# A change to a kernel

A Trainium2 kernel in raw Bass. Each change is traced through the code before it is run; then its result is given, and at the end why.

## The inputs

From the reference program:

~~~python
kernel_name = 'mk_adj_preln_d4_adj_r2_c7b0a1'
~~~

The reference program's inputs, by name, type and shape:

~~~text
x: float32 [8, 1024, 128]
adj: int32 [8, 1024, 1024]
L0_gnn_Wq: float32 [128, 128]
L0_gnn_bq: float32 [128]
L0_gnn_Wk: float32 [128, 128]
L0_gnn_bk: float32 [128]
L0_gnn_Wv: float32 [128, 128]
L0_gnn_bv: float32 [128]
L0_gnn_Wo: float32 [128, 128]
L0_gnn_bo: float32 [128]
L0_gnn_gamma: float32 [128]
L0_gnn_beta: float32 [128]
L1_gnn_weight: float32 [3, 128, 128]
L1_gnn_w_ih: float32 [384, 128]
L1_gnn_w_hh: float32 [384, 128]
L1_gnn_b_ih: float32 [384]
L1_gnn_b_hh: float32 [384]
L2_gnn_W: float32 [256, 128]
L2_gnn_b: float32 [128]
L3_gnn_w_rel1: float32 [2, 128, 128]
L3_gnn_w_root1: float32 [128, 128]
L3_gnn_b1: float32 [128]
L3_gnn_w_rel2: float32 [2, 128, 128]
L3_gnn_w_root2: float32 [128, 128]
L3_gnn_b2: float32 [128]
~~~

## The kernel

This version passes the check below. Parts that the changes do not touch are left out, as marked.

~~~python
import concourse.bass as bass
from concourse import mybir
from contextlib import ExitStack
P = 128
BATCH, NODES, DIM = 8, 1024, 128
TILES = NODES // P
HEADS = 4
HEAD = DIM // HEADS
HALF = 512
HALVES = NODES // HALF
PER_HALF = HALF // P
LAYERS = 3
CONVS = 2
GATES = 3
# ... lines 15 to 21 stand in the diff
RINGS = {"a": 4, "b": 3}
STREAM_A = (
    [(("a_stats", 0), 3), (("a_norm", 0), 5), (("a_q",), 3), (("a_k",), 3), (("a_v",), 2)],
    [(("a_step", s), 2.7) for s in range(STEPS + 2)],
    [(("a_rinv",), 2), (("a_y",), 3), (("a_stats", 1), 4), (("a_ynorm",), 4), (("a_gain",), 5),
     (("a_stats", 2), 4), (("a_norm", 1), 5)]
    + [w for layer in range(LAYERS) for w in (
        [(("a_gather", layer, j), 3.5) for j in range(HALVES)]
# ... lines 30 to 38 stand in the diff
def weave(a, b):
    whole_a, whole_b = sum(w for _, w in a), sum(w for _, w in b)
    order, at_a, at_b, a, b = [], 0.0, 0.0, list(a), list(b)
    while a or b:
        if a and (not b or at_a * whole_b <= at_b * whole_a):
            stage, w = a.pop(0)
            at_a += w
        else:
            stage, w = b.pop(0)
            at_b += w
        order.append(stage)
    return order
# ... lines 51 to 57 stand in the diff
    if name == "a_gather":
        return ["u" + rest]
    if name == "a_gates":
# ... lines 61 to 66 stand in the diff
        return [f"rank_{t}_{j}" for t in range(TILES) for j in range(HALVES)]
    if name == "b_cgather":
        return ["cu" + rest]
    if name == "b_conv":
        return ["cy" + rest]
    return []
def turn_table(order):
    table = {}
    for stream in RINGS:
        names = [n for stage in order if stage[0].startswith(stream) for n in turns_of(stage)]
        table.update((name, (stream, i)) for i, name in enumerate(names))
    return table
def program(nc, A, out):
    f32, f16, bf16 = mybir.dt.float32, mybir.dt.float16, mybir.dt.bfloat16
    i32, f8 = mybir.dt.int32, mybir.dt.float8e4
# ... lines 82 to 86 left out
    with ctx:
        def sb(name, shape, dt):
            return ctx.enter_context(nc.sbuf_tensor(name, shape, dt))
        def sem(name):
            s = ctx.enter_context(nc.semaphore(name))
            sems.append(s)
            return s
        sems = []
        ident = sb("ident", [P, P], f32)
        ident16 = sb("ident16", [P, P], f16)
        upto = sb("upto", [P, P], f16)
        ones16 = sb("ones16", [P, P], f16)
# ... lines 99 to 112 left out
        ones_row = sb("ones_row", [P, NODES], f16)
        slotnum = sb("slotnum", [P, SLOTS + 1], f32)
        raw = sb("raw", [P, 2, NODES], i32)
        edge = sb("edge", [P, TILES, NODES], f16)
        barred = edge[:, :, :].rearrange("p t n -> p (t n)").bitcast(bf16)\
            .rearrange("p (t n) -> p t n", t=TILES)
        edge1 = sb("edge1", [P, TILES, NODES], u8)
        ahead1 = sb("ahead1", [P, TILES, NODES], u8)
# ... lines 121 to 123 left out
        ahT = sb("ahT", [P, NODES], f32)
        h = sb("h", [P, TILES, DIM], f32)
        hT = sb("hT", [P, NODES], f32)
        high = sb("high", [P, TILES, DIM], f16)
        low = sb("low", [P, TILES, DIM], f16)
        ahigh = sb("ahigh", [P, TILES, DIM], f16)
        alow = sb("alow", [P, TILES, DIM], f16)
        stats = [sb(f"stats_{w}", [P, TILES, 6], f32) for w in "ab"]
        meanvar = [sb(f"meanvar_{w}", [P, TILES, 2], f32) for w in "ab"]
        rstd = [sb(f"rstd_{w}", [P, TILES], f32) for w in "ab"]
        shift = [sb(f"shift_{w}", [P, TILES], f32) for w in "ab"]
        ignored = sb("ignored", [P, NODES], f16)
        stack = sb("stack", [P, 2, HEADS, NODES], f16)
        qs, ks = stack[:, 0, :, :], stack[:, 1, :, :]
        v = sb("v", [P, TILES, DIM], f32)
        masked = sb("masked", [P, 2, NODES], f32)
# ... lines 140 to 145 stand in the diff
        attU = sb("attU", [P, NODES], f32)
        rinv = sb("rinv", [P, STEPS], f32)
        rwide = sb("rwide", [P, TILES, HEADS, HEAD], f32)
        qk32 = [attU, rwide[:, :, :, :].rearrange("p a b c -> p (a b c)")]
        uT = sb("uT", [P, NODES], f32)
        auT = attU
        gates = stack[:, :, :, :].rearrange("p a b c -> p (a b c)").bitcast(f32)\
            .rearrange("p (g n) -> p g n", g=8)
        R, X, Z, N = range(4)
        elu = sb("elu", [P, 4, HALF], f32)
        edgeT = sb("edgeT", [P, TILES, NODES], f16)
        onehot = sb("onehot", [P, 2, NODES], f16)
        maxrank = sb("maxrank", [P, TILES, HALVES], f32)
        slots_f = sb("slots_f", [P, TILES], f32)
        slots_all = sb("slots_all", [P, TILES], f32)
        first_f = sb("first_f", [1, TILES], f32)
        extra_i = sb("extra_i", [1, TILES], i32)
        first_i = sb("first_i", [1, TILES], i32)
        outdeg = sb("outdeg", [P, TILES], f32)
        maxdeg = sb("maxdeg", [P, 1], f32)
# ... lines 166 to 171 stand in the diff
        PT = AB[:, 2:4, :]
        O = ctx.enter_context(nc.psum_tensor("O", [P, HALF], f32))
        G = ctx.enter_context(nc.psum_tensor("G", [P, RINGS["b"], HALF], f32))
        const_loaded = sem("const_loaded")
        ident_set = sem("ident_set")
        wgate_made = sem("wgate_made")
        x_loaded = sem("x_loaded")
        raw_loaded = [sem(f"raw_loaded{i}") for i in range(2)]
        edge_ready, edge1_ready, barred_ready = sem("edge_ready"), sem("edge1_ready"), sem("barred_ready")
        outdeg_ready = sem("outdeg_ready")
        maxdeg_ready = sem("maxdeg_ready")
        filled = {w: [sem(f"filled_{w}{i}") for i in range(n)] for w, n in RINGS.items()}
        drained = {w: [sem(f"drained_{w}{i}") for i in range(n)] for w, n in RINGS.items()}
        stats_ready = [sem(f"stats_ready_{w}") for w in "ab"]
        meanvar_ready = [sem(f"meanvar_ready_{w}") for w in "ab"]
        var_ready = [sem(f"var_ready_{w}") for w in "ab"]
        rstd_ready = [sem(f"rstd_ready_{w}") for w in "ab"]
        shift_ready = [sem(f"shift_ready_{w}") for w in "ab"]
        ah_ready = sem("ah_ready")
        ynorm_ready, gain_step, ax_ready = sem("ynorm_ready"), sem("gain_step"), sem("ax_ready")
        ahead1_ready = sem("ahead1_ready")
        h_ready = sem("h_ready")
        high_ready, low_ready = sem("high_ready"), sem("low_ready")
        ahigh_ready, alow_ready = sem("ahigh_ready"), sem("alow_ready")
# ... lines 196 to 202 stand in the diff
        summed, sum_kept = sem("summed"), sem("sum_kept")
        rwide_ready = sem("rwide_ready")
        att_ready = sem("att_ready")
        act_gate = sem("act_gate")
        dve_gate = sem("dve_gate")
        edgeT_ready, rank_ready, slots_summed, slots_known, table_ready = (
            sem("edgeT_ready"), sem("rank_ready"), sem("slots_summed"), sem("slots_known"), sem("table_ready"))
        limit_step, limited = sem("limit_step"), sem("limited")
        onehot_ready = sem("onehot_ready")
# ... lines 212 to 217 stand in the diff
        dve_small = sem("dve_small")
        with nc.Block() as block:
            LOADS = [(wq, A["wqT"]), (wk, A["wkT"]), (wv, A["wvT"]), (wo, A["woT"]), (wih, A["wihT"]),
                     (whh, A["whhT"]), (wmsgT, A["wmsgT"]), (wpool, A["wpool"]), (wroot, A["wroot"]),
                     (wrel, A["wrel"]), (cols, A["cols"]), (rows, A["rows"])]
            @block.sync
            def _(sp):
                for dst, src in LOADS:
                    sp.dma_start(dst[tuple([slice(None)] * len(dst.shape))], src).then_inc(const_loaded, 16)
            @block.gpsimd
            def _(pool):
# ... lines 229 to 231 left out
                nc.gpsimd.memset(ones16[:, :], 1.0)
# ... lines 233 to 237 left out
                for m in (ident, ident16):
                    nc.gpsimd.affine_select(out=m[:, :], in_=m[:, :], compare_op=ALU.not_equal, fill=1.0,
                                            base=0, pattern=[[-1, P]], channel_multiplier=1).then_inc(ident_set, 1)
                nc.gpsimd.affine_select(out=upto[:, :], in_=upto[:, :], compare_op=ALU.is_gt, fill=1.0,
# ... lines 242 to 249 left out
            def _(dve):
                dve.wait_ge(const_loaded, 16 * len(LOADS))
                nc.vector.tensor_scalar(cols[:, BQ:BQ + 1], cols[:, BQ:BQ + 1], HEAD ** -0.5, None, op0=ALU.mult)
# ... lines 253 to 261 left out
        def stages(block, ahead, graph):
            ORDER = [stage for part in range(len(STREAM_A)) for stage in weave(
                STREAM_A[part] if ahead is not None else [], STREAM_B[part] if graph is not None else [])]
            TURN = turn_table(ORDER)
            BANKS = {"a": AB, "b": G}
            def halves(j):
                return slice(j * HALF, (j + 1) * HALF), slice(j * PER_HALF, (j + 1) * PER_HALF)
# ... lines 269 to 274 left out
            def wait_filled(eng, name):
                bank, before, full, _ = place_of(name)
                eng.wait_ge(full, before + 1)
                return bank
            def wait_drained(eng, *names):
                for name in names:
                    _, before, _, empty = place_of(name)
                    eng.wait_ge(empty, before + 1)
            def is_drained(ins, name):
                ins.then_inc(place_of(name)[3], 1)
# ... lines 285 to 287 left out
            @block.sync
            def _(sp):
                if graph is not None:
                    sp.dma_start(edge1[:, :, :], ahead1[:, :, :]).then_inc(edge1_ready, 16)
                if ahead is not None:
                    sp.dma_start(ax[:, :, :], A["x"][bass.ds(ahead, 1), :, :]
                                 .rearrange("o (t p) c -> p (o t) c", p=P)).then_inc(x_loaded, 16)
                    def load_tile(t):
                        if t >= 2:
                            sp.wait_ge(ahead1_ready, t - 1)
                            sp.wait_ge(barred_ready, t - 1)
                        sp.dma_start(raw[:, t % 2, :], A["adj"][bass.ds(ahead, 1), t * P:(t + 1) * P, :]
# ... lines 300 to 311 stand in the diff
                    wait_drained(sp, *(f"cnat{CONVS - 1}_{j}" for j in range(HALVES)))
                    sp.dma_start(out[bass.ds(graph, 1), :, :].rearrange("o (t p) c -> p (o t) c", p=P),
                                 h[:, :, :]).then_inc(stored, 16)
                    sp.wait_ge(stored, 16)
            @block.gpsimd
            def _(pool):
                def rstd_of(w, n):
                    pool.wait_ge(meanvar_ready[w], TILES * (n + 1))
                    nc.gpsimd.tensor_scalar(rstd[w][:, :], meanvar[w][:, :, 1], EPS, None,
                                            op0=ALU.add).then_inc(var_ready[w], 1)
                    pool.wait_ge(var_ready[w], n + 1)
                    nc.gpsimd.tensor_tensor(rstd[w][:, :], rstd[w][:, :], minus_half[:, :],
# ... lines 324 to 333 left out
                for stage in ORDER:
                    if stage[0] == "b_stats":
# ... lines 336 to 344 left out
                    elif stage == ("b_rank",):
# ... lines 346 to 349 left out
            def _(act):
                def affine(w, n, dst, src, func, done):
                    act.wait_ge(shift_ready[w], n + 1)
                    for t in range(TILES):
                        nc.scalar.activation(dst[:, t, :], src[:, t, :], func, scale=rstd[w][:, t:t + 1],
                                             bias=shift[w][:, t:t + 1]).then_inc(done, 1)
                def to_T(name, dst):
                    for j in range(HALVES):
                        bank = wait_filled(act, f"{name}_{j}")
                        is_drained(nc.scalar.activation(dst[:, halves(j)[0]], bank, ACT.Copy), f"{name}_{j}")
                def a_norm(n):
# ... lines 361 to 364 left out
                    to_T(f"ahT{n}", ahT)
                def a_part(i):
                    for j in range(HALVES):
                        act.wait_ge(qk32_ready, HALVES * i + j + 1)
                        nc.scalar.activation(parts[i][0][:, halves(j)[0]], qk32[i][:, halves(j)[0]],
                                             ACT.Copy).then_inc(part_high, 1)
                def a_step(s):
                    if s < STEPS:
                        act.wait_ge(masked_ready, s + 1)
                        if s >= 2:
                            act.wait_ge(turned[1], s - 1)
                        nc.scalar.activation(prob[:, s % 2, :], masked[:, s % 2, :], ACT.Exp, scale=-1.0,
                                             bias=negmax[:, s:s + 1], accum_out=rowsum[:, s:s + 1])\
                            .then_inc(probs_ready, 1)
                    if 1 <= s <= STEPS:
                        for j in range(2):
                            act.wait_ge(turned[j], s)
                            if s > RING:
                                act.wait_ge(summed, (s - 1 - RING) // HEADS + 1)
                            nc.scalar.activation(probT[:, (s - 1) % RING, j * PER_HALF:(j + 1) * PER_HALF, :],
                                                 in_tiles(PT[:, j, :]), ACT.Copy).then_inc(probT_ready[j], 1)
                def a_outdeg(t):
                    act.wait_ge(edge_ready, t + 1)
                    if t:
                        act.wait_ge(outdeg_ready, t)
                    nc.scalar.activation(ignored[:, :], edge[:, t, :], ACT.Copy,
                                         accum_out=outdeg[:, t:t + 1]).then_inc(outdeg_ready, 1)
                def b_norm(n):
                    affine(1, n, h, x, ACT.Relu, h_ready)
                    act.wait_ge(h_ready, TILES * (n + 1))
                    nc.scalar.activation(high[:, :, :], h[:, :, :], ACT.Copy).then_inc(high_ready, 1)
                    to_T(f"hT{n}", hT)
                def a_gather(layer, j):
                    bank = wait_filled(act, f"u{layer}_{j}")
                    is_drained(nc.scalar.activation(auT[:, halves(j)[0]], bank, ACT.Copy), f"u{layer}_{j}")
                def a_gates(layer, j):
                    g = 4 * j
                    for name, place, func, b_ in (("r", R, ACT.Tanh, 0), ("hn", X, ACT.Identity, 2),
                                                  ("z", Z, ACT.Tanh, 1)):
                        bank = wait_filled(act, f"{name}{layer}_{j}")
                        is_drained(nc.scalar.activation(gates[:, g + place, :], bank, func, scale=0.5,
                                                        bias=half_b[:, b_:b_ + 1]), f"{name}{layer}_{j}")
                    wait_drained(act, f"in{layer}_{j}")
                    nc.scalar.activation(gates[:, g + N, :], gates[:, g + X, :], ACT.Tanh,
                                         bias=cols[:, BIH + 2:BIH + 3]).then_inc(act_gate, 1)
                def outdeg_tiles(layer, j):
                    k, n = layer * HALVES + j, LAYERS * HALVES
                    return range(TILES * k // n, TILES * (k + 1) // n)
                def high_of(dst, name, done):
                    for j in range(HALVES):
                        nc.scalar.activation(dst[:, halves(j)[1], :], in_tiles(wait_filled(act, f"{name}_{j}")),
                                             ACT.Copy).then_inc(done, 1)
                def a_edgeT():
                    if graph is not None:
                        act.wait_ge(pool_done, 1)
# ... lines 420 to 425 stand in the diff
                for stage in ORDER:
                    name, args = stage[0], stage[1:]
                    if name == "a_norm":
                        a_norm(*args)
                    elif name in ("a_q", "a_k"):
                        a_part("qk".index(name[2]))
                    elif name == "a_step":
                        a_step(*args)
                    elif name == "a_ynorm":
                        affine(0, 1, ah, ah, ACT.Identity, ynorm_ready)
                    elif name == "a_gather":
                        a_gather(*args)
                        for t in outdeg_tiles(*args):
                            a_outdeg(t)
                    elif name == "a_gates":
                        a_gates(*args)
                    elif name == "a_natural" and args[0] < LAYERS - 1:
                        high_of(ahigh, f"nat{args[0]}", ahigh_ready)
                    elif name == "a_edgeT":
# ... lines 445 to 450 stand in the diff
                        high_of(high, f"cnat{args[0]}", high_ready)
            @block.tensor
            def _(pe):
                def fill(name):
                    bank, before, _, empty = place_of(name)
                    if before:
                        pe.wait_ge(empty, before)
                    return bank
                def is_full(ins, name):
                    ins.then_inc(place_of(name)[2], 1)
                def turn_half(name, j, src):
                    bank = fill(name)
                    for t in range(PER_HALF):
                        last = nc.tensor.transpose(bank[:, t * P:(t + 1) * P], src(j * PER_HALF + t), ident[:, :])
                    is_full(last, name)
                def in_T(src):
                    return lambda t: src[:, t * P:(t + 1) * P]
                def gather(name, j, parts, mask):
                    bank = fill(name)
                    for t in range(TILES):
                        for k, part in enumerate(parts):
                            last = nc.tensor.matmul(bank, part[:, t, :], mask[:, t, halves(j)[0]],
                                                    start=(t == 0 and k == 0),
                                                    stop=(t == TILES - 1 and k == 1))
                    is_full(last, name)
                def a_norm(n):
                    for j in range(HALVES):
                        pe.wait_ge(ah_ready, TILES * n + PER_HALF * (j + 1))
                        turn_half(f"ahT{n}_{j}", j, lambda t: ah[:, t, :])
                def a_part(name, w):
                    for j in range(HALVES):
                        wait_drained(pe, f"ahT0_{j}")
                        bank = fill(f"{name}_{j}")
                        is_full(nc.tensor.matmul(bank, w[:, :], ahT[:, halves(j)[0]], start=True, stop=True),
                                f"{name}_{j}")
                def a_v():
                    for j in range(HALVES):
                        bank = fill(f"v_{j}")
                        for t in range(PER_HALF):
                            last = nc.tensor.matmul(bank[:, t * P:(t + 1) * P], in_T(ahT)(j * PER_HALF + t), wv[:, :],
                                                    start=True, stop=True)
# ... lines 492 to 499 stand in the diff
                        pe.wait_ge(masked_ready, s)
                    for j in range(HALVES):
                        last = nc.tensor.matmul(S[:, halves(j)[0]], qs[:, hd, t * P:(t + 1) * P],
                                                ks[:, hd, halves(j)[0]], start=True, stop=True)
                    last.then_inc(scores_ready, 1)
                def turn_probs(s):
                    pe.wait_ge(probs_ready, s + 1)
                    for j in range(2):
                        if s:
                            pe.wait_ge(probT_ready[j], s)
                        else:
                            pe.wait_ge(drained["a"][2 + j], used_before(("a_step", 0), "a", 2 + j))
                        for t in range(PER_HALF):
                            m = j * PER_HALF + t
                            last = nc.tensor.transpose(PT[:, j, t * P:(t + 1) * P],
                                                       prob[:, s % 2, m * P:(m + 1) * P], ident[:, :])
                        last.then_inc(turned[j], 1)
                def weigh(t):
# ... lines 518 to 521 left out
                    for j in range(2):
                        pe.wait_ge(probT_ready[j], HEADS * (t + 1))
                    for m in range(TILES):
                        for hd in range(HEADS):
                            last = nc.tensor.matmul(O[HEAD * hd:HEAD * (hd + 1), 0:P],
                                                    v[:, m, HEAD * hd:HEAD * (hd + 1)],
                                                    probT[:, (t * HEADS + hd) % RING, m, :],
                                                    start=(m == 0), stop=(m == TILES - 1))
                    last.then_inc(summed, 1)
                def a_step(s):
# ... lines 532 to 535 left out
                    if s > HEADS and s % HEADS == 1:
                        weigh(s // HEADS - 1)
                def a_rinv():
# ... lines 539 to 542 left out
                    for j in range(HALVES):
                        turn_half(f"rinvT_{j}", j, lambda t: rwide[:, t, :, :].rearrange("p a b -> p (a b)"))
                def a_y():
                    for j in range(HALVES):
                        pe.wait_ge(att_ready, j + 1)
                        bank = fill(f"y_{j}")
                        for t in range(PER_HALF):
                            last = nc.tensor.matmul(bank[:, t * P:(t + 1) * P], in_T(attU)(j * PER_HALF + t), wo[:, :],
                                                    start=True, stop=True)
                        is_full(last, f"y_{j}")
                def b_norm(n):
                    for j in range(HALVES):
                        pe.wait_ge(h_ready, TILES * n + PER_HALF * (j + 1))
                        turn_half(f"hT{n}_{j}", j, lambda t: h[:, t, :])
                def a_gather(layer, j):
# ... lines 558 to 560 left out
                    else:
                        wait_drained(pe, f"nat{layer - 1}_0", f"nat{layer - 1}_1")
                    gather(f"u{layer}_{j}", j, (ahigh, alow), edge)
                def a_gates(layer, j):
                    half = halves(j)[0]
# ... lines 566 to 568 left out
                    def gate(name, g, *sides):
                        bank = fill(f"{name}{layer}_{j}")
                        for k, (w, src) in enumerate(sides):
                            last = nc.tensor.matmul(bank, w[:, g * DIM:(g + 1) * DIM], src[:, half],
                                                    start=(k == 0), stop=(k == len(sides) - 1))
                        is_full(last, f"{name}{layer}_{j}")
# ... lines 575 to 579 left out
                def a_natural(layer):
                    for j in range(HALVES):
                        pe.wait_ge(dve_gate, (layer * HALVES + j + 1) * 4)
                        turn_half(f"nat{layer}_{j}", j, in_T(ahT))
                def a_edgeT():
                    pe.wait_ge(limited, 1)
                    for t in range(TILES):
                        bank = fill(f"edgeT_{t}").bitcast(f16)
                        for n in range(TILES):
                            last = nc.tensor.transpose(bank[:, n * P:(n + 1) * P], edge[:, n, t * P:(t + 1) * P],
                                                       ident16[:, :])
                        is_full(last, f"edgeT_{t}")
                def b_rank():
                    for t in range(TILES):
                        for j in range(HALVES):
                            bank = fill(f"rank_{t}_{j}")
                            is_full(nc.tensor.matmul(bank, upto[:, :], edgeT[:, t, halves(j)[0]],
# ... lines 597 to 600 left out
                def b_slot(i):
# ... lines 602 to 604 left out
                    for j in range(HALVES):
                        name = f"slot{i}_{j}"
                        is_full(pick(fill(name), i // FIXED, halves(j)[0], onehot[:, i % 2, :]), name)
                def b_extra():
                    for bank in range(HALVES):
                        pe.wait_ge(drained["b"][bank], used_before(("b_extra",), "b", bank))
                    pe.wait_ge(table_ready, 2)
                    for t in range(TILES):
                        extra = pe.value_load(extra_i[0:1, t:t + 1], min_val=0, max_val=SLOTS - FIXED)
                        first = pe.value_load(first_i[0:1, t:t + 1], min_val=0, max_val=(SLOTS - FIXED) * TILES)
                        with pe.If(extra > 0):
                            with pe.Fori(0, extra) as k:
                                pe.wait_ge(extra_ready, first + (k + 1))
                                for j in range(HALVES):
                                    pick(G[:, j, :], t, halves(j)[0], onehot[:, 0, :]).then_inc(picked[j], 1)
                    for j in range(HALVES):
                        pe.wait_ge(pooled[j], first + (extra + 1))
                def b_pool():
                    pe.wait_ge(pool_done, 1)
                    wait_drained(pe, "hT0_0", "hT0_1")
                    for j in range(HALVES):
                        bank = fill(f"pool_{j}")
                        for t in range(PER_HALF):
                            o, n = bank[:, t * P:(t + 1) * P], j * PER_HALF + t
                            nc.tensor.matmul(o, in_T(hT)(n), wpool[:, 0, :], start=True, stop=False)
                            last = nc.tensor.matmul(o, in_T(uT)(n), wpool[:, 1, :], start=False, stop=True)
# ... lines 631 to 642 stand in the diff
                    else:
                        wait_drained(pe, f"cnat{c - 1}_0", f"cnat{c - 1}_1")
                    gather(f"cu{c}_{j}", j, (high, low), edge1[:, :, :].bitcast(f8))
                def b_conv(c, j):
                    if c == 0:
                        wait_drained(pe, f"hT1_{j}")
                    wait_drained(pe, f"cu{c}_{j}")
                    bank, half = fill(f"cy{c}_{j}"), halves(j)[0]
                    nc.tensor.matmul(bank, wroot[:, c, :], hT[:, half], start=True, stop=False)
                    is_full(nc.tensor.matmul(bank, wrel[:, c, :], uT[:, half], start=False, stop=True), f"cy{c}_{j}")
                def b_cnatural(c):
                    for j in range(HALVES):
                        pe.wait_ge(elu_dve, (c * HALVES + j) * 2 + 2)
                        turn_half(f"cnat{c}_{j}", j, in_T(hT))
                for stage in ORDER:
# ... lines 658 to 676 left out
                    elif name == "a_natural":
                        a_natural(*args)
                    elif name == "a_edgeT":
                        a_edgeT()
                    elif name == "b_norm":
                        b_norm(*args)
                    elif name == "b_rank":
                        b_rank()
                    elif name == "b_slot":
                        b_slot(*args)
                    elif name == "b_extra":
                        b_extra()
                    elif name == "b_pool":
# ... lines 690 to 695 stand in the diff
                        b_conv(*args)
                    elif name == "b_cnatural":
                        b_cnatural(*args)
            @block.vector
            def _(dve):
                small = [0]
                def link(ins):
                    small[0] += 1
                    ins.then_inc(dve_small, 1)
                    dve.wait_ge(dve_small, small[0])
                def mean_and_var(w, n, src):
# ... lines 707 to 715 left out
                def add_row(name, dst, row):
                    for j in range(HALVES):
                        bank = wait_filled(dve, f"{name}_{j}")
                        is_drained(nc.vector.tensor_tensor(
                            dst[:, halves(j)[1], :], in_tiles(bank),
                            rows[:, row:row + 1, :].to_broadcast([P, PER_HALF, DIM]), op=ALU.add), f"{name}_{j}")
# ... lines 722 to 727 left out
                def a_part(i):
                    for j in range(HALVES):
                        half, name = halves(j)[0], f"{'qk'[i]}_{j}"
                        nc.vector.tensor_scalar(qk32[i][:, half], wait_filled(dve, name), (HEAD ** -0.5, 1.0)[i],
# ... lines 732 to 734 left out
                        is_drained(nc.vector.tensor_tensor(parts[i][1][:, half], qk32[i][:, half], parts[i][0][:, half],
                                                           op=ALU.subtract), name)
                def a_step(s):
                    if s < STEPS:
                        dve.wait_ge(scores_ready, s + 1)
                        dve.wait_ge(barred_ready, s // HEADS + 1)
                        if s >= 2:
                            dve.wait_ge(probs_ready, s - 1)
                        nc.vector.tensor_tensor_reduce(out=masked[:, s % 2, :], in0=S[:, :],
                                                       in1=barred[:, s // HEADS, :], scale=-1.0, scalar=3.0e38,
                                                       op0=ALU.add, op1=ALU.min,
                                                       accum_out=negmax[:, s:s + 1]).then_inc(masked_ready, 1)
                    if s > HEADS and s % HEADS == 2:
                        keep_sum(s // HEADS - 1)
                    if s >= HEADS and s % HEADS == 0:
                        t = s // HEADS - 1
# ... lines 751 to 755 left out
                def a_rinv():
                    keep_sum(TILES - 1)
                    dve.wait_ge(probs_ready, STEPS)
                    link(nc.vector.reciprocal(rinv[:, :], rowsum[:, :]))
                    nc.vector.tensor_copy(rwide[:, :, :, :].rearrange("p a b c -> p (a b) c"),
                                          rinv[:, :].unsqueeze(2).to_broadcast([P, STEPS, HEAD])).then_inc(rwide_ready, 1)
                    dve.wait_ge(sum_kept, TILES)
                    for j in range(HALVES):
                        half, name = halves(j)[0], f"rinvT_{j}"
# ... lines 765 to 768 left out
                def a_gain():
                    dve.wait_ge(ynorm_ready, TILES)
                    for src, row, op in ((ah, GAMMA, ALU.mult), (ah, BETA, ALU.add)):
                        link(nc.vector.tensor_tensor(ah[:, :, :], src[:, :, :],
                                                     rows[:, row:row + 1, :].to_broadcast([P, TILES, DIM]), op=op))
                    link(nc.vector.tensor_tensor(ax[:, :, :], ax[:, :, :], ah[:, :, :], op=ALU.add))
# ... lines 775 to 782 left out
                def b_norm(n):
# ... lines 784 to 787 left out
                def a_gates(layer, j):
                    g, half, step = 4 * j, halves(j)[0], (layer * HALVES + j) * 4
# ... lines 790 to 793 left out
                    is_drained(nc.vector.tensor_tensor(gates[:, g + X, :], gates[:, g + X, :],
# ... lines 795 to 805 left out
                def low_of(dst, highs, name, high_is, high_count):
                    for j in range(HALVES):
                        bank, tiles = in_tiles(wait_filled(dve, f"{name}_{j}")), halves(j)[1]
                        dve.wait_ge(high_is, high_count + j)
                        is_drained(nc.vector.tensor_tensor(dst[:, tiles, :], bank, highs[:, tiles, :],
                                                           op=ALU.subtract), f"{name}_{j}")
                def add_to(dst, src, name):
                    for j in range(HALVES):
                        bank, tiles = in_tiles(wait_filled(dve, f"{name}_{j}")), halves(j)[1]
                        is_drained(nc.vector.tensor_tensor(dst[:, tiles, :], src[:, tiles, :], bank, op=ALU.add),
                                   f"{name}_{j}")
                    wait_drained(dve, f"{name}_0", f"{name}_1")
                def a_limit():
                    last = f"u{LAYERS - 1}"
                    wait_filled(dve, f"{last}_0")
                    wait_filled(dve, f"{last}_1")
# ... lines 822 to 824 left out
                    link(nc.vector.tensor_copy(maxdeg_i[:, :], maxdeg_all[0:1, :]))
                    most = dve.value_load(maxdeg_i[0:1, 0:1], min_val=0, max_val=NODES)
# ... lines 827 to 835 left out
                def b_rank():
                    for t in range(TILES):
                        for j in range(HALVES):
                            here = edgeT[:, t, halves(j)[0]]
                            is_drained(nc.vector.tensor_tensor_reduce(
# ... lines 841 to 845 left out
                def b_table():
                    dve.wait_ge(slots_known, 1)
                    link(nc.vector.tensor_scalar(slots_all[0:1, :], slots_all[0:1, :], -float(FIXED), 0.0,
                                                 op0=ALU.add, op1=ALU.max))
                    link(nc.vector.tensor_tensor_scan(first_f[:, :], ones_row[0:1, 0:TILES], slots_all[0:1, :], 0.0,
# ... lines 851 to 854 left out
                    link(nc.vector.memset(uT[:, :], 0.0))
                    set_onehot(0)
                def set_onehot(i):
                    nc.vector.tensor_scalar(onehot[:, i % 2, :], edgeT[:, i // FIXED, :],
                                            slotnum[:, i % FIXED:i % FIXED + 1], None,
                                            op0=ALU.is_equal).then_inc(onehot_ready, 1)
                def b_slot(i):
                    if i + 1 < TILES * FIXED:
# ... lines 863 to 865 left out
                    for j in range(HALVES):
                        half, name = halves(j)[0], f"slot{i}_{j}"
                        if i:
                            wait_drained(dve, f"slot{i - 1}_{j}")
                        is_drained(nc.vector.tensor_tensor(uT[:, half], uT[:, half], wait_filled(dve, name),
                                                           op=ALU.max), name)
                def b_extra():
                    wait_drained(dve, *(f"slot{TILES * FIXED - 1}_{j}" for j in range(HALVES)))
# ... lines 874 to 876 left out
                    for t in range(TILES):
                        extra = dve.value_load(extra_i[0:1, t:t + 1], min_val=0, max_val=SLOTS - FIXED)
                        first = dve.value_load(first_i[0:1, t:t + 1], min_val=0, max_val=(SLOTS - FIXED) * TILES)
                        with dve.If(extra > 0):
                            with dve.Fori(0, extra) as k:
                                for j in range(HALVES):
                                    dve.wait_ge(pooled[j], first + (k + 1))
                                nc.vector.tensor_scalar(onehot[:, 0, :], edgeT[:, t, :],
                                                        slotnum[:, bass.ds(k + FIXED, 1)], None,
                                                        op0=ALU.is_equal).then_inc(extra_ready, 1)
                                for j in range(HALVES):
                                    half = halves(j)[0]
                                    dve.wait_ge(picked[j], first + (k + 1))
                                    nc.vector.tensor_tensor(uT[:, half], uT[:, half], G[:, j, :],
                                                            op=ALU.max).then_inc(pooled[j], 1)
                    for j in range(HALVES):
                        dve.wait_ge(pooled[j], first + (extra + 1))
                    dve.sem_inc(pool_done, 1)
                def b_pool():
                    add_row("pool", h, BPOOL)
                    wait_drained(dve, "pool_0", "pool_1")
# ... lines 898 to 911 stand in the diff
                    bank = wait_filled(dve, name)
                    nc.vector.tensor_scalar(elu[:, 2 * j, :], bank, bias, 0.0, op0=ALU.add,
                                            op1=ALU.min).then_inc(elu_dve, 1)
                    is_drained(nc.vector.tensor_scalar(elu[:, 2 * j + 1, :], bank, bias, 0.0, op0=ALU.add,
                                                       op1=ALU.max), name)
                    wait_drained(dve, name)
                    dve.wait_ge(elu_act, c * HALVES + j + 1)
                    nc.vector.scalar_tensor_tensor(hT[:, half], elu[:, 2 * j, :], -1.0, elu[:, 2 * j + 1, :],
                                                   op0=ALU.add, op1=ALU.add).then_inc(elu_dve, 1)
                for stage in ORDER:
                    name, args = stage[0], stage[1:]
                    if name == "a_stats":
# ... lines 924 to 926 left out
                    elif name in ("a_q", "a_k"):
                        a_part("qk".index(name[2]))
# ... lines 929 to 942 left out
                    elif name == "a_natural":
                        if args[0] < LAYERS - 1:
                            low_of(alow, ahigh, f"nat{args[0]}", ahigh_ready, 2 + HALVES * args[0])
                        else:
                            add_to(ax, ax, f"nat{args[0]}")
                    elif name == "a_limit":
                        a_limit()
                    elif name == "b_stats":
                        mean_and_var(1, args[0], x)
                    elif name == "b_norm":
                        b_norm(*args)
                    elif name == "b_rank":
                        b_rank()
                    elif name == "b_table":
                        b_table()
                    elif name == "b_slot":
                        b_slot(*args)
                    elif name == "b_extra":
                        b_extra()
                    elif name == "b_pool":
                        b_pool()
                    elif name == "b_degree":
                        b_degree()
# ... lines 966 to 984 left out
def kernel(**inputs):
# ... lines 986 to 991 left out
    layout = {
# ... lines 993 to 997 left out
        "wroot": np.stack([a["L3_gnn_w_root1"], a["L3_gnn_w_root2"]], 1),
        "wrel": np.stack([a["L3_gnn_w_rel1"][1], a["L3_gnn_w_rel2"][1]], 1),
        "cols": np.concatenate([column_blocks(a[n]) for n in (
            "L0_gnn_bq", "L0_gnn_bk", "L1_gnn_b_ih", "L1_gnn_b_hh", "L3_gnn_b1", "L3_gnn_b2")], 1),
        "rows": np.broadcast_to(np.stack([a[n] for n in (
# ... lines 1003 to 1010 left out
    out = nc.dram_tensor("out_0_dram", (BATCH, NODES, DIM), mybir.dt.float32, kind="ExternalOutput").ap()
# ... lines 1012 to 1014 left out
~~~

## The check

Each version is built for the chip and then run in the instruction-level simulator with its race detector on. The run must end, and the outputs must be finite and agree with the reference within bounds. A version can fail by a data race, a semaphore race, a deadlock, NaN or inf, wrong values, a read of memory that it has not written, or a refusal by the build. The simulator fills memory that was never written with NaN and refuses most reads of bytes that still belong to an earlier tile.

## Change 1, to the kernel above

~~~diff
--- before.py
+++ after.py
@@ -15,7 +15,7 @@
 STEPS = TILES * HEADS
 RING = 5
 SLOTS = 25
-FIXED = 5
+FIXED = 6
 BIG = 2.0 ** 100
 EPS = 1e-5
 F8_ONE = 0x38
@@ -30,9 +30,10 @@
         + [(("a_gates", layer, j), 6) for j in range(HALVES)] + [(("a_natural", layer), 3)])]
     + [(("a_limit",), 1), (("a_edgeT",), 4)])
 STREAM_B = (
-    [(("b_stats", 0), 3), (("b_rank",), 9), (("b_norm", 0), 5), (("b_table",), 2)],
+    [(("b_stats", 0), 3), (("b_rank",), 9), (("b_norm", 0), 5), (("b_table",), 2),
+     (("b_degree",), 5)],
     [(("b_slot", i), 2.3) for i in range(TILES * FIXED)],
-    [(("b_extra",), 12), (("b_pool",), 5), (("b_stats", 1), 3), (("b_degree",), 4), (("b_norm", 1), 5)]
+    [(("b_extra",), 12), (("b_pool",), 5), (("b_stats", 1), 3), (("b_degrec",), 3), (("b_norm", 1), 5)]
     + [w for c in range(CONVS) for w in (
         [(("b_cgather", c, j), 3.5) for j in range(HALVES)] + [(("b_conv", c, j), 3) for j in range(HALVES)]
         + [(("b_cnatural", c), 3)])])
@@ -51,7 +52,7 @@
 def turns_of(stage):
     name, rest = stage[0], "_".join(map(str, stage[1:]))
     both = {"a_norm": "ahT" + rest, "a_q": "q", "a_k": "k", "a_v": "v", "a_rinv": "rinvT", "a_y": "y",
-            "b_norm": "hT" + rest, "a_natural": "nat" + rest, "b_pool": "pool", "b_degree": "deg",
+            "b_norm": "hT" + rest, "a_natural": "nat" + rest, "b_pool": "pool", "b_degrec": "degrec",
             "b_cnatural": "cnat" + rest}
     if name in both:
         return [f"{both[name]}_{j}" for j in range(HALVES)]
@@ -61,6 +62,8 @@
         return [g + rest for g in ("r", "hn", "in", "z")]
     if name == "a_edgeT":
         return [f"edgeT_{t}" for t in range(TILES)]
+    if name == "b_degree":
+        return ["degcol"]
     if name == "b_slot":
         return [f"slot{rest}_{j}" for j in range(HALVES)]
     if name == "b_rank":
@@ -140,6 +143,7 @@
         prob = sb("prob", [P, 2, NODES], f32)
         parts = [[masked[:, i, :].bitcast(f16)[:, a * NODES:(a + 1) * NODES] for a in range(2)]
                  for i in range(2)]
+        all_parts = masked[:, :, :].rearrange("p a n -> p (a n)").bitcast(f16).rearrange("p (a n) -> p a n", a=4)
         probT = sb("probT", [P, RING, TILES, P], f32)
         negmax = sb("negmax", [P, STEPS], f32)
         rowsum = sb("rowsum", [P, STEPS], f32)
@@ -166,6 +170,8 @@
         maxdeg_all = sb("maxdeg_all", [P, 1], f32)
         maxdeg_i = sb("maxdeg_i", [1, 1], i32)
         count = ignored
+        deg = sb("deg", [P, TILES], f32)
+        degwide = elu[:, 0:2, :].rearrange("p a b -> p (a b)").rearrange("p (t c) -> p t c", t=TILES)
         degrec = sb("degrec", [P, NODES], f32)
         AB = ctx.enter_context(nc.psum_tensor("AB", [P, RINGS["a"], HALF], f32))
         S = AB[:, 0:2, :].rearrange("p a b -> p (a b)")
@@ -196,7 +202,7 @@
         hT_ready = sem("hT_ready")
         qk32_ready = sem("qk32_ready")
         part_high = sem("part_high")
-        stacked = sem("stacked")
+        stacked = [sem(f"stacked{hd}") for hd in range(HEADS)]
         scores_ready, masked_ready, probs_ready = sem("scores_ready"), sem("masked_ready"), sem("probs_ready")
         turned = [sem(f"turned{i}") for i in range(2)]
         probT_ready = [sem(f"probT_ready{i}") for i in range(2)]
@@ -212,6 +218,7 @@
         extra_ready = sem("extra_ready")
         pooled = [sem(f"pooled{i}") for i in range(HALVES)]
         picked = [sem(f"picked{i}") for i in range(HALVES)]
+        degwide_ready = sem("degwide_ready")
         pool_done = sem("pool_done")
         elu_dve, elu_act = sem("elu_dve"), sem("elu_act")
         stored = sem("stored")
@@ -300,12 +307,12 @@
                                      .rearrange("o p m -> p (o m)")).then_inc(raw_loaded[t % 2], 16)
                     load_tile(0)
                     load_tile(1)
-                    for i, dst in enumerate((qs, ks)):
-                        wait_drained(sp, *(f"{'qk'[i]}_{j}" for j in range(HALVES)))
-                        for rows_, part in enumerate(((0, 1, 0, 1), (0, 0, 1, 1))[i]):
-                            for hd in range(HEADS):
-                                sp.dma_start(dst[HEAD * rows_:HEAD * (rows_ + 1), hd, :],
-                                             parts[i][part][HEAD * hd:HEAD * (hd + 1), :]).then_inc(stacked, 16)
+                    wait_drained(sp, *(f"{w}_{j}" for w in "qk" for j in range(HALVES)))
+                    for hd in range(HEADS):
+                        for block_, (q_part, k_part) in enumerate(((0, 0), (1, 0), (0, 1), (1, 1))):
+                            sp.dma_start(stack[HEAD * block_:HEAD * (block_ + 1), :, hd, :],
+                                         all_parts[HEAD * hd:HEAD * (hd + 1), q_part:2 + k_part + 1:2 + k_part - q_part, :])\
+                                .then_inc(stacked[hd], 16)
                     for t in range(2, TILES):
                         load_tile(t)
                 if graph is not None:
@@ -420,6 +427,8 @@
                     for t in range(TILES):
                         bank = wait_filled(act, f"edgeT_{t}")
                         is_drained(nc.scalar.activation(edgeT[:, t, :], bank.bitcast(f16), ACT.Copy), f"edgeT_{t}")
+                def b_degrec():
+                    to_T("degrec", degrec)
                 def b_conv(c, j):
                     act.wait_ge(elu_dve, (c * HALVES + j) * 2 + 1)
                     nc.scalar.activation(elu[:, 2 * j, :], elu[:, 2 * j, :], ACT.Exp).then_inc(elu_act, 1)
@@ -445,6 +454,8 @@
                         a_edgeT()
                     elif name == "b_norm":
                         b_norm(*args)
+                    elif name == "b_degrec":
+                        b_degrec()
                     elif name == "b_conv":
                         b_conv(*args)
                     elif name == "b_cnatural" and args[0] < CONVS - 1:
@@ -492,8 +503,9 @@
                         is_full(last, f"v_{j}")
                 def scores(s):
                     t, hd = s // HEADS, s % HEADS
+                    if s < HEADS:
+                        pe.wait_ge(stacked[hd], 16 * 4)
                     if s == 0:
-                        pe.wait_ge(stacked, 16 * 2 * 4 * HEADS)
                         for bank in (0, 1):
                             pe.wait_ge(drained["a"][bank], used_before(("a_step", 0), "a", bank))
                     else:
@@ -631,12 +643,16 @@
                         is_full(last, f"pool_{j}")
                 def b_degree():
                     pe.wait_ge(edge1_ready, 16)
-                    for j in range(HALVES):
-                        bank = fill(f"deg_{j}")
-                        for t in range(TILES):
-                            last = nc.tensor.matmul(bank, ones16[:, :], edge1[:, t, halves(j)[0]].bitcast(f8),
-                                                    start=(t == 0), stop=(t == TILES - 1))
-                        is_full(last, f"deg_{j}")
+                    bank = fill("degcol")
+                    for t in range(TILES):
+                        for n in range(TILES):
+                            last = nc.tensor.matmul(bank[:, t:t + 1], edge1[:, n, t * P:(t + 1) * P].bitcast(f8),
+                                                    ones16[:, 0:1], start=(n == 0), stop=(n == TILES - 1))
+                    is_full(last, "degcol")
+                def b_degrec():
+                    pe.wait_ge(degwide_ready, 1)
+                    for j in range(HALVES):
+                        turn_half(f"degrec_{j}", j, lambda t: degwide[:, t, :])
                 def b_cgather(c, j):
                     if c == 0:
                         pe.wait_ge(low_ready, 2)
@@ -690,6 +706,8 @@
                         b_pool()
                     elif name == "b_degree":
                         b_degree()
+                    elif name == "b_degrec":
+                        b_degrec()
                     elif name == "b_cgather":
                         b_cgather(*args)
                     elif name == "b_conv":
@@ -898,14 +916,15 @@
                     link(nc.vector.scalar_tensor_tensor(x[:, :, :], h[:, :, :], 0.0, x[:, :, :],
                                                         op0=ALU.max, op1=ALU.add))
                 def b_degree():
-                    for j in range(HALVES):
-                        bank = wait_filled(dve, f"deg_{j}")
-                        is_drained(nc.vector.tensor_scalar(degrec[:, halves(j)[0]], bank, 1.0, None, op0=ALU.max),
-                                   f"deg_{j}")
-                    wait_drained(dve, "deg_0", "deg_1")
-                    link(nc.vector.reciprocal(degrec[:, :], degrec[:, :]))
+                    is_drained(nc.vector.tensor_scalar(deg[:, :], wait_filled(dve, "degcol")[:, 0:TILES], 1.0, None,
+                                                       op0=ALU.max), "degcol")
+                    wait_drained(dve, "degcol")
+                    link(nc.vector.reciprocal(deg[:, :], deg[:, :]))
+                    nc.vector.tensor_copy(degwide[:, :, :],
+                                          deg[:, :].unsqueeze(2).to_broadcast([P, TILES, P])).then_inc(degwide_ready, 1)
                 def b_cgather(c, j):
                     bank, half = wait_filled(dve, f"cu{c}_{j}"), halves(j)[0]
+                    wait_drained(dve, f"degrec_{j}")
                     is_drained(nc.vector.tensor_tensor(uT[:, half], bank, degrec[:, half], op=ALU.mult), f"cu{c}_{j}")
                 def b_conv(c, j):
                     bias, half, name = cols[:, BCONV + c:BCONV + c + 1], halves(j)[0], f"cy{c}_{j}"
~~~

### Trace

1. The diff, hunk by hunk.
- `FIXED` goes from 5 to 6: slot loops, `slotnum` indices and `SLOTS - FIXED`.
- `STREAM_B`: `b_degree` moves to part 0 after `b_table`; `b_degrec` is new in part 2.
- `turns_of`: `degrec_0/1` and `degcol` replace `deg_0/1` on ring "b" (banks of `G`).
- `all_parts`: a four-row f16 view of `masked`.
- `deg` [P, 8] f32 is new; `degwide` is a view of `elu[:, 0:2, :]`.
- `stacked` becomes four semaphores; `degwide_ready` is new.
- SP: 32 stacking DMAs become 16, four per head, each carrying a q part and a k part.
- ACT gains `b_degrec` and its dispatch.
- PE `scores` waits on `stacked[hd]` for 64; PE `b_degree` is rewritten and `b_degrec` added with its dispatch.
- DVE `b_degree` is rewritten; `b_cgather` waits for `degrec_j`.

2. `FIXED = 6`. Slots run i = 0..47. At i = 0 `set_onehot` uses tile 0, column 0; at i = 23 it uses tile 3, column 5; at i = 47 tile 7, column 5. The last slot uses `onehot[:, 1, :]`, as i = 39 did before, so `b_extra` taking `onehot[:, 0, :]` keeps its parity. In `b_extra`, k is at most 18, and column k + 6 is at most 24 of `SLOTS + 1` = 26. In range.

3. New stationary operand in `b_degree`. `edge1[:, n, t * P:(t + 1) * P].bitcast(f8)` is [128, 128], and `ones16[:, 0:1]` is [128, 1], so the output is `bank[:, t:t + 1]`, [128, 1] in fp32. For t = 0, n runs 0..7 with `start` at n = 0; then t = 1 begins. Does that `start` damage column 0? The Trainium skill's PSUM page says `first_mm` clears the bits of the bank and not its data, and column 0 gets no further addition after n = 7. Groups run one after another, so columns 0..7 survive. Value at (p, t): the sum of column t*128+p of the adjacency, which is the in-degree the old code had in row form. `pe.wait_ge(edge1_ready, 16)` stands before the first read.

4. DVE side of `b_degree`. The bank is awaited by `wait_filled(dve, "degcol")`, columns 0:8 go to `deg`, `wait_drained(dve, "degcol")` precedes the reciprocal, `link` precedes the copy, and the copy raises `degwide_ready`. PE waits for 1. Each same-engine read has its semaphore.

5. Does anything overwrite `degwide` between part 0 and part 2? The printed writers of `elu` are `b_conv` on DVE and ACT. DVE reaches `b_conv(0, 0)` only after `b_cgather(0, 0)` and `b_cgather(0, 1)`, which wait for `degrec_0` and `degrec_1` drained. Those drains follow ACT's reads of banks filled by PE after its transposes of `degwide`. So the first `b_conv` write is after the last read.

6. `degrec` values. `turn_half` puts `degwide[:, t, :]` transposed at tile t: element (c, p) is the reciprocal at (p, t), the same for every c. Half 0 takes t = 0..3, half 1 t = 4..7. ACT writes `degrec` through `to_T`, and `wait_drained(dve, f"degrec_{j}")` comes before each multiply. The layout matches the old buffer.

7. Indices of the merged DMAs. `masked` per partition is 2048 f32, or 4096 f16 in four rows: q high, q low, k high, k low. (0,0) gives `0:3:2`, rows 0 and 2; (1,0) gives `1:3:1`, rows 1 and 2; (0,1) gives `0:4:3`, rows 0 and 3; (1,1) gives `1:4:2`, rows 1 and 3. The old lists were q (0,1,0,1) and k (0,0,1,1), so each block agrees. Source and destination are both [32, 2, 1024], with partitions in dim 0 only. Each head gets four DMAs of 16, which is the awaited 64; the full sum means all four have landed.

8. What else did the old wait guard? `pe.wait_ge(stacked, 16 * 2 * 4 * HEADS)` held `scores(0)` until all 32 DMAs were done. Those DMAs read `masked`, because `parts` are views of it, and DVE's `a_step` writes `masked`. Now `scores(0)` waits for `stacked[0]` only.

9. Trip s = 0. PE passes `stacked[0]` >= 64 and the drained banks, runs two matmuls and raises `scores_ready` to 1. DVE waits `scores_ready` >= 1 and `barred_ready` >= 1; the waits under `if s >= 2` do not apply. It then writes `masked[:, 0, :]`, all 128 partitions and 1024 f32. In f16 terms those are rows 0 and 1 of `all_parts`: q high and q low of every head.

10. Who still reads them? The DMAs of hd = 1 read partitions 32..63 of row 0 or 1, hd = 2 reads 64..95, hd = 3 reads 96..127. Their completions go to `stacked[1]` to `stacked[3]`, awaited by PE only in `scores(1)` to `scores(3)`. DVE never waits on them, directly or through `scores(0)`.

11. Can another wait order them? `barred_ready` 1 belongs to adjacency tile 0, whose load is issued before the stacking and depends on nothing there. Could queue order help? It would have to make head 0's completion imply that of later DMAs, and nothing does so: the Trainium skill's DMA page says only the completion semaphore gives order, and that nothing orders transfers across the 16 engines. Lines 532 to 535 of PE's `a_step` are not shown; no wait there after `scores(0)` could hold back an increment attached to its matmul, and a wait ahead of it is not visible.

12. Trip s = 1: `scores(1)` waits `stacked[1]` and `masked_ready` 1, then DVE writes `masked[:, 1, :]`, the k parts, while heads 2 and 3 may still be read. Trip s = 2 covers head 3 too late. The fault repeats.

13. Weighing. The degree path, the `elu` alias, the slot count and the DMA slices all close. The per-head split of `stacked` drops the order between the stacking DMAs of heads 1 to 3 and DVE's first write of `masked`. That is an unordered read and write of the same SBUF bytes on every schedule; stale or corrupted q parts would be only its possible consequence. The forecast is a reported data race on `masked`.

Verdict before the run: it fails with a data race (chance of passing: 4 in 100).

### Result

The version failed with a data race.

~~~text
RaceCondition: Single-core race (core 0)
WRITE(masked) without proper synchronization with prior op READ(masked) that updates stacked1 to 16, but this WRITE only waited on stacked1 >= 0. The prior op is SDMA packets on HWDGE queue of SP (qSPDynamicHW) engines 0,1,2,3,4,5,6,7,8,9,10,11,12,13,14,15 (#19 on engine 0).
Prior Instruction I-169 :  SP DMACopy out=[dt.float16@stack_set+1024:[[8192, 32], [4096, 2], [1, 1024]]] in=[dt.float16@masked_set+131072:[[4096, 32], [2048, 2], [1, 1024]]] queue=qSPDynamicHW mode=Copy oob_is_err=True cce_op=AluOpType.bypass single_packet=False ant_dge_precooked=False  update:S[stacked1]+=16
Current Instruction I-1815 : DVE TENSOR_TENSOR_REDUCE_ADD_MIN wait:S[barred_ready]>=1 out=[dt.float32@masked_set:[[2048, 128], [1, 1024]], dt.float32@negmax_set:[[32, 128], [1, 1]]] in=[dt.float32@AB_set:[[2048, 128], [1, 1024]], dt.bfloat16@edge_set:[[8192, 128], [1, 1024]], 300000000000000000000000000000000000000, -1] isa_opcode=174 verify=True op_name=TENSOR_TENSOR_REDUCE_ADD_MIN rd1_en=True subdim=0 shape=CustomDveShape.TTSS imm2=0.0 row=1 perf_max=0 stateful=False 
~~~

## Trying a fix

Steps 8 to 11 found it. In I-169, input offset 131072 is 32 * 4096, and output offset 1024 selects `hd` 1. I-1815 writes `masked` having waited for `stacked1` >= 0. DVE needs all four `stacked` totals before `s == 0`; PE can keep its per-head waits.

~~~diff
--- before.py
+++ after.py
@@ -756,4 +756,7 @@
                     if s < STEPS:
                         dve.wait_ge(scores_ready, s + 1)
+                        if s == 0:
+                            for ready in stacked:
+                                dve.wait_ge(ready, 16 * 4)
                         dve.wait_ge(barred_ready, s // HEADS + 1)
                         if s >= 2:
~~~

Each semaphore gets four increments of 16, so 64 on all four means that every read of `masked` has ended before DVE's first write; the write at `s == 1` follows in DVE order. The DMAs need only the q and k drains of earlier stages, so no waiting cycle appears. The remaining risk is a second fault, such as a left-out use of `elu` meeting `degwide`, or the rewritten degree path; that seems small. Chance of passing: 87 in 100.

The patched version passed the check.

The run confirms that DVE's waits restore the missing order; it was not made on a chip. The patch cures the fault: all 16 stacking DMAs read q parts, which the write at `s == 0` overwrites, so that write must be ordered after all of them. DVE does not itself need all four waits, as the try says: `scores_ready` >= 1 already follows PE's wait for `stacked[0]`, so DVE's wait on `stacked[0]` is surplus and harmless. It gives up most of the per-head overlap, because `scores(1)` waits for `masked_ready`. The four waits before `scores(0)` would also cure it, but give up that step's head start. No run tested the degree path alone.

## Why change 1 failed

The rule is in the message: a write must be ordered after an earlier read of the same bytes. Before the change, `pe.wait_ge(stacked, 16 * 2 * 4 * HEADS)` held `scores(0)` for 512, all 32 DMAs, and DVE inherited that order through `scores_ready`.

A chip is exposed too: nothing that DVE waits for shows that the reads of heads 1 to 3 are done, so DVE could overwrite parts still being read (not run).

The trace in hindsight. The forecast was right. Steps 8 to 10 decided it: the split wait, DVE's write at s = 0, and the unfinished reads of heads 1 to 3.

Step 12 is false in "Trip s = 2 covers head 3 too late": `scores(2)` waits for `stacked[2]`, head 2; head 3 is awaited only by `scores(3)`. So in the failing version DVE's write at s = 2 is also unordered with head 3.

Step 11 touched the left-out opening of PE's `a_step`; the message shows that no wait there covered `stacked1` for DVE's write. In the patched version the waits at `s == 0` also cover DVE's writes at s = 1 and s = 2, which come later in DVE's order.

To carry over. When one wait for all DMAs is split into a wait per consumer, check every instruction that relied on the old total, directly or through another engine: here a writer of the DMAs' source buffer, found through an alias of that buffer.
